# A change to a kernel

A Trainium2 kernel in raw Bass. Each change is traced through the code before it is run; then its result is given, and at the end why.

## The inputs

From the reference program:

~~~python
kernel_name = 'mk_early_fusion_embed_d1_tok_img768_r4_4d7ee8'
~~~

The reference program's inputs, by name, type and shape:

~~~text
x: float32 [16, 3, 224, 224]
x_txt: int32 [16, 512]
L0_tok_W: float32 [768, 192]
L0_tok_b: float32 [192]
L0_tok_cls: float32 [1, 192]
L0_tok_pos_embed: float32 [1, 197, 192]
L0_txt_basin_coords: float32 [32000, 64]
L0_txt_proj_w: float32 [192, 64]
L0_txt_norm_w: float32 [192]
L0_attn_w_key: float32 [512, 192]
L0_attn_w_value: float32 [512, 192]
L0_attn_w_query: float32 [512, 192]
L0_attn_w_gate: float32 [8, 192]
L0_attn_w_out: float32 [192, 512]
L0_ffn_router_w: float32 [192, 8]
L0_ffn_w_gate: float32 [8, 192, 192]
L0_ffn_w_up: float32 [8, 192, 192]
L0_ffn_w_down: float32 [8, 192, 192]
L0_ffn_ws_gate: float32 [192, 768]
L0_ffn_ws_up: float32 [192, 768]
L0_ffn_ws_down: float32 [768, 192]
L0_ffn_sg_w: float32 [192, 1]
L0_ffn_sg_b: float32 [1]
~~~

## The kernel

This version passes the check below. Parts that the changes do not touch are left out, as marked.

~~~python
import concourse.bass as bass
from concourse import mybir
from contextlib import ExitStack
F32 = mybir.dt.float32
F32R = mybir.dt.float32r
BF16 = mybir.dt.bfloat16
I32 = mybir.dt.int32
U32 = mybir.dt.uint32
ACT = mybir.ActivationFunctionType
ALU = mybir.AluOpType
AX = mybir.AxisListType
P = 128
B, T, D = 16, 709, 192
DA, DB = 128, D - 128
NPATCH, SIDE, PX = 196, 14, 16
NTXT, BASIN, VOCAB = 512, 64, 32000
# ... lines 17 to 19 left out
TPAD = NCH * STEP
HB = B // 2
NE, HE, HS = 8, 192, 768
CAP = B * TPAD + P
NTILE = -(-((2 * B * TPAD + NE * (P - 1)) // P) // 4) * 4
DUMMY = NE * CAP
NDUMMY = NTILE - 2 * B * TPAD // P
ROWS = DUMMY + NDUMMY * P
DECAY, WRITE = 0.95, 0.1
LN_EPS, RMS_EPS = 1e-5, 1e-8
def mm(nc, out, pairs, start=True, stop=True):
    for n, (lhsT, rhs) in enumerate(pairs):
        last = nc.tensor.matmul(out, lhsT, rhs, start=start and n == 0, stop=stop and n == len(pairs) - 1)
# ... lines 33 to 38 stand in the diff
    with eng.Fori(peel, n // ring) as i:
        if turn:
            turn(i)
        for u in range(ring):
# ... lines 43 to 48 stand in the diff
def done2(c):
    return c + 3
def free2(c):
    return c + 1
def prepare(nc, I, scratch, W, C):
    hbuf = scratch["hbuf"]
    ctx = ExitStack()
    sems = []
    with ctx:
        def sb(name, shape, dt=F32):
            return ctx.enter_context(nc.sbuf_tensor(name, shape, dt))
# ... lines 60 to 70 left out
        cls_row = sb("cls_row", [B, D])
        pos0_row = sb("pos0_row", [B, D])
        cls_out = sb("cls_out", [B, D])
        zeros = sb("zeros", [P, D])
        projn = sb("projn", [P, 2, 2, BASIN])
        projT = sb("projT", [P, D])
        normw = sb("normw", [P, D])
        ids = sb("ids", [P, B, 4], I32)
        idsf = sb("idsf", [P, B, 4])
        idneg = sb("idneg", [P, B, 4])
        ids_ok = sb("ids_ok", [P, B, 4], U32)
# ... lines 82 to 89 left out
        tmp_i = sb("tmp_i", [P, 1], I32)
        part_i = sb("part_i", [P, 1], I32)
# ... lines 92 to 95 left out
        ps_tT = [pb(f"ps_tT{n}", [P, 512]) for n in range(2)]
# ... lines 97 to 101 left out
        s_small = sem("small_in")
# ... lines 103 to 106 left out
        s_pst = sem("patch_staged")
        s_pout = [sem(f"patch_stored{n}") for n in range(2)]
# ... lines 109 to 114 left out
        s_ident = sem("ident_done")
        s_drow = sem("decay_row")
        s_dcol = sem("decay_column")
        s_projT = sem("projT_product")
        s_projTc = sem("projT_done")
# ... lines 120 to 127 left out
        s_msq = sem("mean_square")
        s_rinv = sem("rms_inverse")
        s_tst = sem("text_staged")
        s_tout = [sem(f"text_stored{n}") for n in range(2)]
# ... lines 132 to 147 left out
        for e0 in (0, 4):
# ... lines 149 to 151 left out
            pieces.append(([(lambda r, q=q: pairs4(r)[q:q + DB, :, 0:HE], wg[DA:D, e0:e0 + 4, :]) for q in (0, 64)]
# ... lines 153 to 173 left out
        def _(sp):
# ... lines 175 to 178 left out
            def small():
                sp.dma_start(bias_bc[:, :], I["L0_tok_b"].partition_broadcast(98)).then_inc(s_small, 16)
                sp.dma_start(posb[:, :, :], pos[0, 1:NPATCH + 1, :].rearrange("(g p) d -> p g d", p=98)).then_inc(s_small, 16)
                sp.dma_start(cls_row[:, :], I["L0_tok_cls"][0, :].partition_broadcast(B)).then_inc(s_small, 16)
                sp.dma_start(pos0_row[:, :], pos[0, 0, :].partition_broadcast(B)).then_inc(s_small, 16)
                sp.dma_start(normw[:, :], I["L0_txt_norm_w"].partition_broadcast(P)).then_inc(s_small, 16)
                for q in range(2):
                    sp.dma_start(projn[:, 0, q, :], I["L0_txt_proj_w"][0:P, :]).then_inc(s_small, 16)
                    sp.dma_start(projn[0:DB, 1, q, :], I["L0_txt_proj_w"][P:D, :]).then_inc(s_small, 16)
                sp.dma_start(W["rw_a"][:, 0:NE], I["L0_ffn_router_w"][0:DA, :]).then_inc(s_small, 16)
                sp.dma_start(W["rw_b"][:, 0:NE], I["L0_ffn_router_w"][DA:D, :]).then_inc(s_small, 16)
                sp.dma_start(W["rw_a"][:, NE:NE + 1], I["L0_ffn_sg_w"][0:DA, :]).then_inc(s_small, 16)
                sp.dma_start(W["rw_b"][:, NE:NE + 1], I["L0_ffn_sg_w"][DA:D, :]).then_inc(s_small, 16)
                sp.dma_start(C["sgb"][:, :], I["L0_ffn_sg_b"].partition_broadcast(P)).then_inc(s_small, 16)
            def images(c, b, r):
                if not (isinstance(c, int) and c < 4):
                    sp.wait_ge(s_pmm, done2(c - 4))
                for s in range(2):
                    for ch in range(3):
                        q = (3 * s + ch) * PX
                        src = I["x"][bass.ds(c, 1), ch, :, :].rearrange("b (n i) w -> (b i) n w", i=PX)
# ... lines 200 to 205 left out
            with sp.Fori(1, B // 4) as i:
                for u in range(4):
                    images(4 * i + u, u, i)
            for u in range(2):
                sp.wait_ge(s_pout[u], 16 * HB + 16)
                sp.wait_ge(s_tout[u], 16 * HB + 16)
# ... lines 212 to 214 left out
        def _(pool):
            nc.gpsimd.memset(zeros[:, :], 0.0).then_inc(s_zero, 1)
            nc.gpsimd.memset(C["ident"][:, :], 0.0).then_inc(s_zero, 1)
# ... lines 218 to 230 left out
            nc.gpsimd.affine_select(out=C["ident"][:, :], in_=C["ident"][:, :], compare_op=ALU.not_equal, fill=1.0,
                                    base=0, pattern=[[-1, P]], channel_multiplier=1).then_inc(s_ident, 1)
            nc.gpsimd.affine_select(out=C["tri"][:, :], in_=C["tri"][:, :], compare_op=ALU.is_ge, fill=1.0,
                                    base=0, pattern=[[-1, P]], channel_multiplier=1).then_inc(s_ident, 1)
            pool.wait_ge(s_idok, 1)
            pool.sem_inc(s_idc, 2)
            pool.sem_inc(s_rinv, 2)
            def gather(c, b, r):
                pool.wait_ge(s_bT, free2(c))
                nc.gpsimd.tensor_copy(idc[b][:, :], ids_ok[:, bass.ds(c, 1), :].rearrange("p a j -> p (a j)")).then_inc(s_idc, 1)
                pool.wait_ge(s_idc, done2(c))
                pool.sem_inc(s_apart, 1)
                for j in range(4):
                    nc.gpsimd.indirect_dma_start(basin[b][:, j, :], None, I["L0_txt_basin_coords"],
                                                 bass.IndirectOffsetOnAxis(ap=idc[b][:, j:j + 1], axis=0)).then_inc(s_bas[b], 16)
            def rms_inverse(c, b, r):
                pool.wait_ge(s_msq, done2(c))
                pool.wait_ge(s_tst, free2(c))
                nc.gpsimd.tensor_tensor(rinv[b][:, :], msq[b][:, :], C["neghalf"][:, 0:4], ALU.pow).then_inc(s_rinv, 1)
            pipeline(pool, B, 2, [(0, gather), (3, rms_inverse)], peel=2)
        @block.scalar
        def _(act):
# ... lines 253 to 259 left out
            act.dma_start(hbuf[T:TPAD, :, :].rearrange("t b d -> b t d"), zeros[:, :].unsqueeze(1)[0:B, :, :].to_broadcast([B, TPAD - T, D])).then_inc(s_zout, 16)
# ... lines 261 to 264 left out
            act.sem_inc(s_bTc, 2)
            act.sem_inc(s_ssq, 2)
# ... lines 267 to 273 left out
            def leads(c, b, r):
                if isinstance(c, int) and c < len(pieces) - 1:
                    lead(c)
            def basin_columns(c, b, r):
                act.wait_ge(s_bT, done2(c))
                act.wait_ge(s_emb, free2(c))
                nc.scalar.activation(basinT[b][:, :, :], ps_tT[b][:, 0:2 * P].rearrange("p (j n) -> p j n", j=2), ACT.Copy).then_inc(s_bTc, 1)
            def squares(c, b, r):
                act.wait_ge(s_emb, done2(c))
                act.wait_ge(s_msq, free2(c))
# ... lines 284 to 287 left out
            def store_patches(c, b, r):
                act.wait_ge(s_pst, done2(c))
                dst = hbuf[1:1 + NPATCH, bass.ds(c, 1), :].rearrange("(g p) b d -> p (g b) d", p=98)
                act.dma_start(dst, pstage[b][:, :, :]).then_inc(s_pout[b], 16)
            def store_text(c, b, r):
                act.wait_ge(s_tst, done2(c))
                dst = hbuf[1 + NPATCH:T, bass.ds(c, 1), :].rearrange("(p j) b d -> p (j b) d", j=4)
                act.dma_start(dst, tstage[b][:, :, :]).then_inc(s_tout[b], 16)
            pipeline(act, B, 2, [(4, store_text), (1, basin_columns), (1, store_patches), (2, squares), (0, leads)], peel=len(pieces) // 2)
            lead(len(pieces) - 1)
        @block.vector
        def _(dve):
            dve.wait_ge(s_iota, 5)
            nc.vector.tensor_scalar(tmp_i[:, :], part_i[:, :], 3, None, ALU.arith_shift_right).then_inc(s_const, 1)
            dve.wait_ge(s_const, 1)
            nc.vector.tensor_copy(s_f[:, :], tmp_i[:, :]).then_inc(s_const, 1)
            dve.wait_ge(s_const, 2)
            nc.vector.tensor_scalar(C["maskf"][:, :, :, :], C["maskf"][:, :, :, :], s_f[:, 0:1], None, ALU.is_gt).then_inc(s_const, 1)
            for s in range(STEP):
                nc.vector.memset(drow[0:1, 0, s * P // STEP:(s + 1) * P // STEP], DECAY ** s)
                last = nc.vector.memset(drow[0:1, 1, :].rearrange("p (a s) -> p a s", s=STEP)[:, :, s:s + 1],
# ... lines 309 to 311 left out
            nc.vector.tensor_copy(C["decay"][:, :], ps_tT[0][:, 0:2]).then_inc(s_const, 1)
# ... lines 313 to 315 left out
            nc.vector.tensor_scalar(idneg[:, :, :], idsf[:, :, :], 0.0, float(VOCAB), ALU.is_lt, ALU.mult).then_inc(s_const, 1)
            dve.wait_ge(s_const, 6)
            nc.vector.tensor_tensor(idsf[:, :, :], idsf[:, :, :], idneg[:, :, :], ALU.add).then_inc(s_const, 1)
            dve.wait_ge(s_const, 7)
            nc.vector.tensor_scalar(ids_ok[:, :, :], idsf[:, :, :], 0.0, float(VOCAB - 1), ALU.max, ALU.min).then_inc(s_idok, 1)
            dve.wait_ge(s_small, 16 * 14)
            nc.vector.tensor_tensor(posb[:, :, :], posb[:, :, :], bias_bc[:, :].unsqueeze(1).to_broadcast([98, 2, D]), ALU.add).then_inc(s_posb, 1)
            nc.vector.tensor_tensor(cls_out[:, :], cls_row[:, :], pos0_row[:, :], ALU.add).then_inc(s_cls, 1)
            dve.wait_ge(s_projT, 1)
            nc.vector.tensor_copy(projT[:, :], ps_tT[1][:, 0:D]).then_inc(s_projTc, 1)
            for u in range(2):
                dve.sem_inc(s_pout[u], 16)
                dve.sem_inc(s_tout[u], 16)
            for s in (s_pst, s_tst, s_msq):
                dve.sem_inc(s, 2)
            dve.wait_ge(s_posb, 1)
            def rest(n):
                whole, hi, lo = split_views(n)
                dve.wait_ge(s_hi, n + 1)
                nc.vector.tensor_tensor(lo, whole, hi.bitcast(F32), ALU.subtract).then_inc(s_lo, 1)
            def rests(c, b, r):
                if isinstance(c, int) and c < len(pieces) - 1:
                    rest(c)
            def stage_patches(c, b, r):
                dve.wait_ge(s_pmm, done2(c))
                dve.wait_ge(s_pout[b], 16 * r + 16)
                nc.vector.tensor_tensor(pstage[b][:, :, :], ps_img[b][0:98, 0:2 * D].rearrange("p (g d) -> p g d", g=2),
                                        posb[:, :, :], ALU.add).then_inc(s_pst, 1)
            def mean_square(c, b, r):
                dve.wait_ge(s_ssq, done2(c))
                dve.wait_ge(s_rinv, free2(c))
                nc.vector.tensor_scalar(msq[b][:, :], ssq[b][:, :], 1.0 / D, RMS_EPS, ALU.mult, ALU.add).then_inc(s_msq, 1)
            def stage_text(c, b, r):
                dve.wait_ge(s_rinv, done2(c))
                dve.wait_ge(s_tout[b], 16 * r + 16)
                for j in range(4):
                    last = nc.vector.scalar_tensor_tensor(
                        out=tstage[b][:, j, :], in0=ps_emb[b][:, j % 2, j // 2 * D:(j // 2 + 1) * D],
                        scalar=rinv[b][:, j:j + 1], in1=normw[:, :], op0=ALU.mult, op1=ALU.mult)
                last.then_inc(s_tst, 1)
            pipeline(dve, B, 2, [(3, stage_text), (0, stage_patches), (0, rests), (2, mean_square)], peel=len(pieces) // 2)
            rest(len(pieces) - 1)
        @block.tensor
        def _(pe):
            pe.wait_ge(s_drow, 1)
# ... lines 361 to 373 stand in the diff
                pe.wait_ge(s_img[b], 96 * r + 96)
                pe.wait_ge(s_pst, free2(c))
                for g in range(2):
                    for j in range(8):
                        px = img[b][:, 7 * g:7 * g + 7, :].rearrange("p n (w j) -> p n w j", j=PX)[:, :, :, j]
# ... lines 379 to 385 stand in the diff
                    last = nc.tensor.transpose(ps_tT[b % 2][:, j * P:(j + 1) * P],
                                               basin[b % 2][:, 2 * j:2 * j + 2, :].rearrange("p j k -> p (j k)"), C["ident"][:, :])
                last.then_inc(s_bT, 1)
            def embed(c, b, r):
                pe.wait_ge(s_bTc, done2(c))
                pe.wait_ge(s_tst, free2(c))
                for j in range(4):
                    last = nc.tensor.matmul(ps_emb[b % 2][:, j % 2, j // 2 * D:(j // 2 + 1) * D],
# ... lines 394 to 400 stand in the diff
    ctx = ExitStack()
    sems = []
    NF = TPAD // P
    TAIL = TPAD - NF * P
    BLK = [P] * NF + [TAIL]
    NB = NF + 1
    SPLIT = [(0, 368), (368, TPAD)]
    PER = 4 + NB
    with ctx:
        def sb(name, shape, dt=F32):
            return ctx.enter_context(nc.sbuf_tensor(name, shape, dt))
# ... lines 412 to 428 left out
        wkT = [sb("wkT_a", [DA, 4, P]), sb("wkT_b", [DB, 4, P])]
        wvT = [sb("wvT_a", [DA, 4, P]), sb("wvT_b", [DB, 4, P])]
        woT = sb("woT", [P, 4, D])
        wgT = [sb("wgT_a", [DA, NH]), sb("wgT_b", [DB, NH])]
        x0T = [sb("x0T_a", [DA, TPAD]), sb("x0T_b", [DB, TPAD])]
# ... lines 434 to 461 left out
        ident = C["ident"]
        hb = scratch["hbuf"]
        @block.sync
        def _(sp):
# ... lines 466 to 470 left out
            sp.dma_start(wo[0:DB, 1, :], I["L0_attn_w_out"][P:D, :]).then_inc(s_w, 16)
# ... lines 472 to 477 left out
            for h in range(NH):
# ... lines 479 to 483 left out
                if h == 1:
                    sp.dma_start(columns[DA:D, 0:c0, :], kqT_b[0:DB, :, :].rearrange("d (c s) h -> d c (s h)", s=STEP)).then_inc(s_tab, 16)
                if h == 3:
                    sp.dma_start(columns[DA:D, c0:NCH, :], kqT_b[DB:P, 0:TPAD - c0 * STEP, :].rearrange("d (c s) h -> d c (s h)", s=STEP)).then_inc(s_tab, 16)
# ... lines 488 to 495 left out
        def _(act):
            act.wait_ge(s_wTp, 1)
            for n, wT in enumerate((wkT[0], wkT[1], wvT[0], wvT[1])):
                r = DA if n % 2 == 0 else DB
# ... lines 500 to 503 left out
            nc.scalar.activation(wgT[1][:, :], ps[6][0:DB, NH:2 * NH], ACT.Copy).then_inc(s_wT, 1)
# ... lines 505 to 533 left out
        def _(dve):
# ... lines 535 to 545 left out
            nc.vector.tensor_scalar(vare[:, :], mv[:, :, 1], LN_EPS, None, ALU.add).then_inc(s_var, 1)
# ... lines 547 to 557 left out
            nc.vector.tensor_scalar(gscale[:, 0:NF, :], gsc[:, 0:NF, :], 1.0, C["decay"][:, 1:2], ALU.add, ALU.mult).then_inc(s_gs, 1)
            nc.vector.tensor_scalar(gscale[0:TAIL, NF, :], gsc[0:TAIL, NF, :], 1.0, C["decay"][0:TAIL, 1:2], ALU.add, ALU.mult).then_inc(s_gs, 1)
            dve.wait_ge(s_gs, 2)
            for h in range(NH):
                for half, (a, b) in enumerate(SPLIT):
                    fill, r0 = 4 * h + 2 * half + 1, DB * half
                    dve.wait_ge(s_bank, fill + 1)
                    nc.vector.tensor_copy(kqT_b[r0:r0 + DB, 0:b - a, h], ps[4 + fill % 4][r0:r0 + DB, 0:b - a]).then_inc(s_evD, 1)
            for h in range(NH):
# ... lines 567 to 569 left out
                for k in range(1, NB, 2):
# ... lines 571 to 574 left out
                    nc.vector.tensor_scalar(r[0:n, k, D:2 * D], bank[0:n, D:2 * D], gscale[0:n, k, h:h + 1], None, ALU.mult).then_inc(s_evD, 1)
        @block.tensor
        def _(pe):
# ... lines 578 to 587 left out
            nc.tensor.transpose(ps[6][0:DB, NH:2 * NH], wgt[:, DA:D], ident[0:NH, 0:NH]).then_inc(s_wTp, 1)
# ... lines 589 to 637 left out
def tokens(nc, I, scratch, C, W):
    ctx = ExitStack()
    sems = []
    with ctx:
        def sb(name, shape, dt=F32):
            return ctx.enter_context(nc.sbuf_tensor(name, shape, dt))
        def ring(name, shape, dt=F32):
# ... lines 645 to 714 left out
        ident = C["ident"]
# ... lines 716 to 720 left out
        def _(sp):
# ... lines 722 to 738 left out
            for b in range(RING):
                sp.sem_inc(s_h2_out[b], 16)
                sp.sem_inc(s_x2T_out[b], 32)
# ... lines 742 to 746 left out
        def _(pool):
            pool.sem_inc(s_rs, RING)
# ... lines 749 to 764 left out
            def scatter(c, b, r):
                pool.wait_ge(s_slot, done(c))
                pool.wait_ge(s_x2r, done(c))
                pool.sem_inc(s_apart_pool, 1)
# ... lines 769 to 775 left out
        def _(act):
            for s in (s_x1T, s_x2T, s_x2r, s_Ms, s_x1, s_hx, s_x2):
                act.sem_inc(s, RING)
# ... lines 779 to 783 left out
            def x2_columns(c, b, r):
# ... lines 785 to 787 left out
                nc.scalar.activation(x2b[b][:, :], ps_x2[0:DB, 2 * P:4 * P], ACT.Copy).then_inc(s_x2T, 1)
# ... lines 789 to 814 left out
            def x1_columns(c, b, r):
# ... lines 816 to 818 left out
                nc.scalar.activation(x1b[b][:, :], ps_x1[0:DB, 2 * P:4 * P], ACT.Copy).then_inc(s_x1T, 1)
# ... lines 820 to 822 left out
        def _(dve):
# ... lines 824 to 827 left out
            for s in (s_nb1, s_nb2, s_st1, s_ag1, s_ve1, s_sc, s_M, s_h2, s_st2, s_ag2, s_ve2, s_lg, s_mx, s_ix,
                      s_oh, s_ohs, s_ld, s_pb8, s_prod, s_slf, s_slot):
                dve.sem_inc(s, RING)
# ... lines 831 to 834 left out
            def moments1(c, b, r):
                dve.wait_ge(s_st1, done(c))
                dve.sem_inc(s_apart_dve, 1)
                nc.vector.bn_aggr(mv1[b][:, 0, :], st1[b][:, 0, :])
                nc.vector.bn_aggr(mv1[b][:, 1, :], st1[b][:, 1, :]).then_inc(s_ag1, 1)
            def variance1(c, b, r):
                dve.wait_ge(s_ag1, done(c))
                dve.wait_ge(s_rs, free(c))
                nc.vector.tensor_scalar(vp[b][:, 0:2], mv1[b][:, :, 1], LN_EPS, None, ALU.add).then_inc(s_ve1, 1)
            def shift1(c, b, r):
# ... lines 845 to 847 left out
                nc.vector.scalar_tensor_tensor(out=nb1[b][:, :], in0=mv1[b][:, :, 0], scalar=-1.0, in1=rp[b][:, 0:2],
                                               op0=ALU.mult, op1=ALU.mult).then_inc(s_nb1, 1)
            def shift2(c, b, r):
                dve.wait_ge(s_rs, done(c + NORM2))
                dve.wait_ge(s_x2, free(c))
                nc.vector.scalar_tensor_tensor(out=nb2[b][:, :], in0=mv2[b][:, :, 0], scalar=-1.0,
                                               in1=rp[(b + NORM2) % RING][:, 2:4],
                                               op0=ALU.mult, op1=ALU.mult).then_inc(s_nb2, 1)
            def masked(c, b, r):
                dve.wait_ge(s_scp, done(c))
                nc.vector.tensor_tensor(sc[b][:, :], ps_sc[:, 0:2 * P], C["maskf"][:, :, :, :].rearrange("p a s b -> p (a s b)"),
                                        ALU.mult).then_inc(s_sc, 1)
            def state(c, b, r):
# ... lines 861 to 866 left out
                nc.vector.scalar_tensor_tensor(out=Mb[n][:, :], in0=ps_m[0:DB, D:2 * D], scalar=c16, in1=Msb[b][:, :],
                                               op0=ALU.mult, op1=ALU.add).then_inc(s_M, 1)
            def residual(c, b, r):
# ... lines 870 to 873 left out
                nc.vector.scalar_tensor_tensor(out=h2[b][:, :, :], in0=ps_o[:, 0:2 * D].rearrange("p (a d) -> p a d", a=2),
                                               scalar=C["decay"][:, 0:1], in1=hx[b][:, :, :],
                                               op0=ALU.mult, op1=ALU.add).then_inc(s_h2, 1)
# ... lines 877 to 880 left out
            def moments2(c, b, r):
                dve.wait_ge(s_st2, done(c))
                dve.sem_inc(s_apart_dve, 1)
                nc.vector.bn_aggr(mv2[b][:, 0, :], st2[b][:, 0, :])
                nc.vector.bn_aggr(mv2[b][:, 1, :], st2[b][:, 1, :]).then_inc(s_ag2, 1)
            def variance2(c, b, r):
                dve.wait_ge(s_ag2, done(c))
                dve.wait_ge(s_rs, free(c + NORM2))
                nc.vector.tensor_scalar(vp[(b + NORM2) % RING][:, 2:4], mv2[b][:, :, 1], LN_EPS, None, ALU.add).then_inc(s_ve2, 1)
# ... lines 890 to 892 left out
            def highest(c, b, r):
                dve.wait_ge(s_lg, done(c))
                dve.sem_inc(s_apart_dve, 1)
                nc.vector.max(mx[b][:, 0, :], lg[b][:, 0, 0:NE])
                nc.vector.max(mx[b][:, 1, :], lg[b][:, 1, 0:NE]).then_inc(s_mx, 1)
            def chosen(c, b, r):
                dve.wait_ge(s_mx, done(c))
                dve.sem_inc(s_apart_dve, 1)
                nc.vector.max_index(ix[b][:, 0, :], mx[b][:, 0, :], lg[b][:, 0, 0:NE])
                nc.vector.max_index(ix[b][:, 1, :], mx[b][:, 1, :], lg[b][:, 1, 0:NE]).then_inc(s_ix, 1)
                nc.vector.tensor_tensor(C["pre"][:, bass.ds(2 * c, 2), 0:1], mx[b][:, :, 0:1], mx[b][:, :, 1:2], ALU.subtract)
                nc.vector.tensor_scalar(C["pre"][:, bass.ds(2 * c, 2), 1:2], lg[b][:, :, NE:NE + 1], C["sgb"][:, 0:1], None, ALU.add)
# ... lines 905 to 910 left out
            def onehot_sum(c, b, r):
                dve.wait_ge(s_oh, done(c))
                pair = oh[b][:, :, :].rearrange("p (a k) e -> p a k e", k=2)
                nc.vector.tensor_tensor(ohs[b][:, :, :], pair[:, :, 0, :], pair[:, :, 1, :], ALU.add).then_inc(s_ohs, 1)
            def load_chunk(c, b, r):
                dve.wait_ge(s_ohs, done(c))
                nc.vector.tensor_tensor(ldc[b][:, :], ohs[b][:, 0, :], ohs[b][:, 1, :], ALU.add).then_inc(s_ld, 1)
            def load_sum(c, b, r):
                n = (b + 1) % RING
                dve.wait_ge(s_ld, 2 * c + RING + 1)
                nc.vector.tensor_tensor(ld[n][:, :], ld[b][:, :], ldc[b][:, :], ALU.add).then_inc(s_ld, 1)
            def bases(c, b, r):
                dve.wait_ge(s_posp, done(c))
                nc.vector.tensor_tensor(pb8[b][:, :, :], ps_pos[:, 0:2 * NE].rearrange("p (a e) -> p a e", a=2),
                                        C["ebase"][:, :].unsqueeze(1).to_broadcast([P, 2, NE]), ALU.add).then_inc(s_pb8, 1)
            def chosen_bases(c, b, r):
                dve.wait_ge(s_pb8, done(c))
                nc.vector.tensor_tensor(prod[b][:, :, :].rearrange("p (a k) e -> p a k e", k=2),
                                        oh[b][:, :, :].rearrange("p (a k) e -> p a k e", k=2),
                                        pb8[b][:, :, :].unsqueeze(2).to_broadcast([P, 2, 2, NE]), ALU.mult).then_inc(s_prod, 1)
# ... lines 931 to 933 left out
            def slots(c, b, r):
                dve.wait_ge(s_slf, done(c))
                nc.vector.tensor_copy(C["slots"][:, bass.ds(c, 1), :].rearrange("p c k -> p (c k)"), slf[b][:, :])
                if not (isinstance(r, int) and r == 0):
                    dve.wait_ge(s_scat[b], 64 * r)
                nc.vector.tensor_copy(slu[b][:, :], slf[b][:, :]).then_inc(s_slot, 1)
            pipeline(dve, NCH, RING, [(1, shift1), (5, shift2), (7, load_chunk), (4, residual), (7, load_sum), (0, stats1),
# ... lines 941 to 947 left out
        def _(pe):
            for s in (s_x1Tp, s_scp, s_om, s_mp, s_x2Tp, s_lgp, s_posp):
                pe.sem_inc(s, RING)
            pe.wait_ge(s_init, 1)
            def columns(out, x, s):
                for half in range(2):
                    nc.tensor.transpose(out[:, half * P:(half + 1) * P], x[:, half, 0:DA], ident[:, :])
                    last = nc.tensor.transpose(out[0:DB, (2 + half) * P:(3 + half) * P], x[:, half, DA:D], ident[:, :])
# ... lines 956 to 974 left out
            def writes(c, b, r):
# ... lines 976 to 978 left out
                mm(nc, ps_m[0:DB, D:2 * D], [(kqvo[b][:, DA:D], kqvo[b][:, D:2 * D])]).then_inc(s_mp, 1)
# ... lines 980 to 997 left out
                                              (C["ones"][:, :], ld[b][:, :])]).then_inc(s_posp, 1)
            pipeline(pe, NCH, RING, [(7, positions), (6, logits), (2, scores), (2, writes), (1, x1_transposes), (5, x2_transposes),
                                (3, attend)], peel=3)
    nc.clear_and_free_semaphores(sems)
    nc.all_engine_barrier()
# ... lines 1003 to 1008 stand in the diff
    ctx = ExitStack()
    sems = []
    with ctx:
        def sb(name, shape, dt=F32):
            return ctx.enter_context(nc.sbuf_tensor(name, shape, dt))
# ... lines 1014 to 1024 left out
        padu = sb("padu", [P, NE], U32)
        nti = sb("nti", [P, NE], I32)
        ntf = sb("ntf", [P, NE])
        ends = sb("ends", [1, NE])
        tno = sb("tno", [1, NTILE])
        past = sb("past", [1, NE, NTILE])
# ... lines 1031 to 1040 stand in the diff
        xc = pair("xc", [P, 3, P], F32R)
        sg = pair("sg", [P, HE])
        hm = pair("hm", [P, HE])
        hs2 = pair("hs2", [P, 2 * HE], F32R)
        hc = pair("hc", [P, 3, P], F32R)
        y = [sb(f"y_{n}", [P, D]) for n in range(TURN)]
# ... lines 1047 to 1050 left out
        s_cntp, s_step, s_iota, s_pad, s_padded, s_rows, s_table = (sem(n) for n in
                                                            ("count_product", "table_step", "tile_numbers", "pad_rows", "padded", "tile_rows", "table"))
        s_zrow = sem("zero_row")
        s_x_in = [sem(f"x_in{n}") for n in range(TURN)]
        s_y_out = [sem(f"y_out{n}") for n in range(TURN)]
# ... lines 1056 to 1065 left out
        def _(pool):
            nc.gpsimd.iota(tno[:, :], pattern=[[1, NTILE]], base=0, channel_multiplier=0,
# ... lines 1068 to 1071 left out
            for e in range(NE):
                nc.gpsimd.indirect_dma_start(scratch["xs"], bass.IndirectOffsetOnAxis(ap=padu[:, e:e + 1], axis=0),
                                             zrow[:, :], None).then_inc(s_padded, 16)
            pool.wait_ge(s_padded, 16 * NE)
            pool.sem_inc(s_xl, TURN)
# ... lines 1077 to 1079 left out
            pipeline(pool, NTILE, TURN, [(0, x_rest)])
        @block.sync
        def _(sp):
            for n in range(TURN):
                sp.sem_inc(s_y_out[n], 16)
            sp.wait_ge(s_padded, 16 * NE)
            sp.wait_ge(s_rows, 1)
            def load(t, b, r):
                if not (isinstance(t, int) and t < TURN):
                    sp.wait_ge(s_xl, tile_done(t - TURN))
                row = sp.value_load(tile_row[0:1, bass.ds(t, 1)], min_val=0, max_val=ROWS - P)
                sp.dma_start(xt[b][:, :], scratch["xs"][bass.ds(row, P), :]).then_inc(s_x_in[b], 16)
            def store(t, b, r):
                sp.wait_ge(s_y, tile_done(t))
                sp.dma_start(scratch["ys"][bass.ds(t * P, P), :], y[b][:, :]).then_inc(s_y_out[b], 16)
            pipeline(sp, NTILE, TURN, [(8, store), (0, load)], peel=2)
            for n in range(TURN):
                sp.wait_ge(s_y_out[n], 16 * (NTILE // TURN) + 16)
        @block.scalar
        def _(act):
            for s in (s_xh, s_sg, s_hh, s_hc, s_y1):
                act.sem_inc(s, TURN)
# ... lines 1102 to 1121 left out
            pipeline(act, NTILE, TURN, [(3, h_lead), (0, x_lead), (2, silu), (5, y_copy), (4, h_copy)], peel=2)
        @block.vector
        def _(dve):
            n = [0]
            def step(ins):
                n[0] += 1
                ins.then_inc(s_step, 1)
                dve.wait_ge(s_step, n[0])
            step(nc.vector.tensor_copy(ident_r[:, :], C["ident"][:, :]))
            dve.wait_ge(s_cntp, 1)
            step(nc.vector.tensor_copy(cnt[:, :], ps_xT[0][:, 0:NE]))
            step(nc.vector.tensor_tensor(padf[:, :], cnt[:, :], C["ebase"][:, :], ALU.add))
            nc.vector.tensor_scalar(padu[:, :], padf[:, :], C["partf"][:, 0:1], None, ALU.add).then_inc(s_pad, 1)
            step(nc.vector.tensor_scalar(nti[:, :], cnt[:, :], float(P - 1), None, ALU.add))
            step(nc.vector.tensor_scalar(nti[:, :], nti[:, :], P.bit_length() - 1, None, ALU.arith_shift_right))
            step(nc.vector.tensor_copy(ntf[:, :], nti[:, :]))
            step(nc.vector.tensor_copy(ends[:, :], ntf[0:1, :]))
            for e in range(1, NE):
                step(nc.vector.tensor_tensor(ends[:, e:e + 1], ends[:, e:e + 1], ends[:, e - 1:e], ALU.add))
            step(nc.vector.tensor_scalar(C["jump"][:, :], ntf[:, :], -float(P), float(CAP), ALU.mult, ALU.add))
            dve.wait_ge(s_iota, 1)
            step(nc.vector.tensor_tensor(past[:, :, :], tno[:, :].unsqueeze(1).to_broadcast([1, NE, NTILE]),
                                         ends[:, :].unsqueeze(2).to_broadcast([1, NE, NTILE]), ALU.is_ge))
            step(nc.vector.tensor_tensor(leap[:, :, :], past[:, :, :], C["jump"][0:1, :].unsqueeze(2).to_broadcast([1, NE, NTILE]), ALU.mult))
            step(nc.vector.reduce_sum(rf[:, :], leap[:, :, :].rearrange("p e t -> p t e"), AX.X))
            step(nc.vector.scalar_tensor_tensor(out=rf[:, :], in0=tno[:, :], scalar=float(P), in1=rf[:, :], op0=ALU.mult, op1=ALU.add))
            nc.vector.tensor_copy(tile_row[:, :], rf[:, :]).then_inc(s_rows, 1)
            step(nc.vector.reduce_sum(ef[:, :], past[:, :, :].rearrange("p e t -> p t e"), AX.X))
            nc.vector.memset(efp[:, :, :], 0.0)
            step(nc.vector.memset(pack[:, :], 0.0))
            step(nc.vector.tensor_scalar(efp[:, 2:2 + NTILE // TURN, :].rearrange("p q f -> p (q f)"), ef[:, :],
                                         float(NE - 1), None, ALU.min))
# ... lines 1154 to 1162 stand in the diff
                dve.wait_ge(s_xT, tile_done(t))
                dve.wait_ge(s_gu, tile_done(t - 2))
                nc.vector.tensor_copy(xc[b % 2][:, :, :].rearrange("p a n -> p (a n)"), ps_xT[b % 2][:, 0:3 * P]).then_inc(s_xc, 1)
            def hidden(t, b, r):
                dve.wait_ge(s_sg, tile_done(t))
                dve.wait_ge(s_hl, tile_done(t - 2))
                nc.vector.tensor_tensor(hm[b % 2][:, :], sg[b % 2][:, :], ps_gu[b % 2][:, HE:2 * HE], ALU.mult).then_inc(s_hm, 1)
# ... lines 1170 to 1172 left out
            def y_add(t, b, r):
                dve.wait_ge(s_y1, tile_done(t))
                nc.vector.tensor_tensor(y[b][:, :], ps_y[b % 2][:, D:2 * D], y[b][:, :], ALU.add).then_inc(s_y, 1)
            pipeline(dve, NTILE, TURN, [(3, h_rest), (6, y_add), (1, x_copy), (2, hidden)], peel=2)
        @block.tensor
        def _(pe):
            mm(nc, ps_xT[0][:, 0:NE], [(C["ones"][:, :], C["load"][:, :])]).then_inc(s_cntp, 1)
            for s in (s_xT, s_gu, s_hT, s_yp):
                pe.sem_inc(s, TURN)
            pe.wait_ge(s_table, 1)
# ... lines 1183 to 1187 left out
                mm(nc, out, [(x[:, 0, :], wa[0][:, at]), (x[:, 0, :], wa[1][:, at]), (x[:, 2, :], wa[0][:, at]),
                             (x[:, 1, :], wb[0][:, at]), (x[:, 1, :], wb[1][:, at])]).then_inc(s, 1)
            def x_columns(t, b, r):
                pe.wait_ge(s_xl, tile_done(t))
                pe.wait_ge(s_xc, tile_done(t - 2))
                columns(ps_xT[b % 2], xs2[b % 2], s_xT)
# ... lines 1194 to 1206 stand in the diff
            def h_columns(t, b, r):
                pe.wait_ge(s_hl, tile_done(t))
# ... lines 1209 to 1215 stand in the diff
                nc.tensor.matmul(out[:, 0:2 * D], x[:, 0, :], W["dn_a"][:, bass.ds(e * (2 * D), 2 * D)], start=True, stop=False)
                nc.tensor.matmul(out[:, 0:2 * D], x[:, 1, :], W["dn_b"][:, bass.ds(e * (2 * D), 2 * D)], start=False, stop=False)
                nc.tensor.matmul(out[:, 0:D], x[:, 2, :], W["dn_a"][:, bass.ds(e * (2 * D), D)], start=False, stop=True).then_inc(s_yp, 1)
            pipeline(pe, NTILE, TURN, [(GATE_UP, gate_up), (1, x_columns), (DOWN, down), (4, h_columns)], peel=2,
                     turn=load_experts)
    nc.clear_and_free_semaphores(sems)
    nc.all_engine_barrier()
def combine(nc, scratch, C, W, out):
# ... lines 1224 to 1226 left out
    with ctx:
        def sb(name, shape, dt=F32):
            return ctx.enter_context(nc.sbuf_tensor(name, shape, dt))
        def ring(name, shape, dt=F32):
# ... lines 1231 to 1268 left out
        def at(dram, c):
            return dram[bass.ds(c, 1)].rearrange("c a b -> (c a) b")
# ... lines 1271 to 1273 left out
        def _(sp):
            def loads(c, b, r):
                sp.wait_ge(s_xl, free(c))
                sp.dma_start(xa[b][:, :], at(scratch["x2T"], c)[0:DA, :]).then_inc(s_x_in[b], 16)
                for q in (0, DB):
                    sp.dma_start(xb[b][q:q + DB, :], at(scratch["x2T"], c)[DA:D, :]).then_inc(s_x_in[b], 16)
                sp.wait_ge(s_o1, free(c))
                sp.dma_start(h2[b][:, :, :].rearrange("p a d -> p (a d)"), at(scratch["h2"], c)).then_inc(s_h2_in[b], 16)
            def store(c, b, r):
                sp.wait_ge(s_o, done(c))
                steps = T - c * STEP if isinstance(c, int) and c == NCH - 1 else STEP
                for half in range(2):
                    dst = out.rearrange("(k a) t d -> a t k d", a=2)[half, bass.ds(c * STEP, steps), :, :]
                    sp.dma_start(dst, oo[b][0:steps * HB, half, :]).then_inc(s_o_out[b], 16)
            for b in range(RING):
                sp.sem_inc(s_o_out[b], 32)
            pipeline(sp, NCH, RING, [(0, loads), (5, store)], peel=2)
# ... lines 1291 to 1293 left out
        def _(pool):
            pool.sem_inc(s_slu, RING)
            pool.wait_ge(s_gidx, 1)
            def gather(c, b, r):
                pool.wait_ge(s_o, free(c))
                nc.gpsimd.tensor_copy(slu[b][:, :], gidx[:, bass.ds(c, 1), :].rearrange("p c k -> p (c k)")).then_inc(s_slu, 1)
                pool.wait_ge(s_slu, done(c))
                pool.sem_inc(s_apart, 1)
                for j in range(4):
                    nc.gpsimd.indirect_dma_start(yy[b][:, j, :], None, scratch["ys"],
                                                 bass.IndirectOffsetOnAxis(ap=slu[b][:, j:j + 1], axis=0)).then_inc(s_y_in[b], 16)
            pipeline(pool, NCH, RING, [(0, gather)])
        @block.scalar
        def _(act):
            nc.scalar.activation(th[:, :, :], C["pre"][:, :, :], ACT.Tanh, scale=0.5).then_inc(s_th, 1)
            act.sem_inc(s_xh, RING)
            for s in (s_sg, s_ph):
                act.sem_inc(s, MP)
            def x_lead(c, b, r):
                act.wait_ge(s_x_in[b], 48 * r + 48)
                act.wait_ge(s_g, done3(c - RING, MP - 1) if not isinstance(c, int) or c >= RING else 1)
# ... lines 1315 to 1329 left out
        def _(dve):
            for s in (s_xl, s_o1, s_ob, s_o2, s_o):
                dve.sem_inc(s, RING)
            for s in (s_pm, s_pl):
                dve.sem_inc(s, MP)
# ... lines 1335 to 1346 left out
            nc.vector.tensor_scalar(gg[:, :, 1:2], th[:, :, 0:1], -0.5, 0.5, ALU.mult, ALU.add).then_inc(s_gs, 1)
            dve.wait_ge(s_gs, 1)
            nc.vector.tensor_tensor(C["gates"][:, :, 0:2], gg[:, :, :], beta[:, :].unsqueeze(2).to_broadcast([P, 2 * NCH, 2]),
                                    ALU.mult).then_inc(s_gates, 1)
            dve.wait_ge(s_gates, 1)
            def x_rest(c, b, r):
                dve.wait_ge(s_xh, done(c))
                nc.vector.tensor_tensor(xal[b][:, :], xa[b][:, :], xah[b][:, :].bitcast(F32), ALU.subtract)
                nc.vector.tensor_tensor(xbh[b][DB:P, :], xb[b][DB:P, :], xbh[b][DB:P, :].bitcast(F32), ALU.subtract).then_inc(s_xl, 1)
            def hiddens(c, b, r):
                for m in range(MP + 1):
                    if m < MP:
                        dve.wait_ge(s_sg, done3(c, m))
                        dve.wait_ge(s_pl, done3(c - 1, m))
                        nc.vector.tensor_tensor(pm[m][:, :], sg[m][:, :], ps_u[m][:, :], ALU.mult).then_inc(s_pm, 1)
# ... lines 1362 to 1393 left out
        def _(pe):
            pe.sem_inc(s_g, MP)
            pe.sem_inc(s_d, RING)
# ... lines 1397 to 1422 left out
def launch_program(nc, I, out):
# ... lines 1424 to 1433 left out
    with ctx:
        def sb(name, shape, dt=F32):
            return ctx.enter_context(nc.sbuf_tensor(name, shape, dt))
# ... lines 1437 to 1442 left out
        C = {"ident": sb("ident", [P, P]), "tri": sb("tri", [P, P], BF16), "ones": sb("ones", [P, P], BF16),
# ... lines 1444 to 1472 left out
~~~

## The check

Each version is built for the chip and then run in the instruction-level simulator with its race detector on. The run must end, and the outputs must be finite and agree with the reference within bounds. A version can fail by a data race, a semaphore race, a deadlock, NaN or inf, wrong values, a read of memory that it has not written, or a refusal by the build. The simulator fills memory that was never written with NaN and refuses most reads of bytes that still belong to an earlier tile.

## Change 1, to the kernel above

~~~diff
--- before.py
+++ after.py
@@ -33,6 +33,8 @@
     return last
 def pipeline(eng, n, ring, stages, peel=1, turn=None):
     for s in range(ring * peel):
+        if turn and s % ring == 0:
+            turn(s // ring)
         for lag, body in stages:
             if s >= lag:
                 body(s - lag, (s - lag) % ring, (s - lag) // ring)
@@ -43,6 +45,8 @@
             for lag, body in stages:
                 body(ring * i + u - lag, (u - lag) % ring, i + (u - lag) // ring)
     for s in range(n, n + max(lag for lag, _ in stages)):
+        if turn and s % ring == 0:
+            turn(s // ring)
         for lag, body in stages:
             if s - lag < n:
                 body(s - lag, (s - lag) % ring, (s - lag) // ring)
@@ -361,13 +365,8 @@
             for k in range(2):
                 last = nc.tensor.matmul(ps_tT[0][:, k:k + 1], drow[0:1, k, :], one1[:, :], start=True, stop=True)
             last.then_inc(s_dcol, 1)
-            pe.wait_ge(s_small, 16 * 14)
-            pe.wait_ge(s_ident, 2)
-            nc.tensor.transpose(ps_tT[1][:, 0:P], projn[:, 0, :, :].rearrange("p q k -> p (q k)"), C["ident"][:, :])
-            nc.tensor.transpose(ps_tT[1][:, P:D], projn[0:DB, 1, :, :].rearrange("p q k -> p (q k)"), C["ident"][0:DB, 0:DB]).then_inc(s_projT, 1)
             pe.wait_ge(s_tokw, 96)
             pe.wait_ge(s_const, 4)
-            pe.wait_ge(s_projTc, 1)
             for s in (s_pmm, s_bT, s_emb):
                 pe.sem_inc(s, 2)
             def patches(c, b, r):
@@ -379,7 +378,16 @@
                         last = nc.tensor.matmul(ps_img[b % 2][0:98, g * D:(g + 1) * D], px, tokw[:, j, :],
                                                 start=j == 0, stop=j == 7)
                 last.then_inc(s_pmm, 1)
+            def projection(c, b, r):
+                if isinstance(c, int) and c == 0:
+                    pe.wait_ge(s_small, 16 * 14)
+                    pe.wait_ge(s_ident, 2)
+                    nc.tensor.transpose(ps_tT[1][:, 0:P], projn[:, 0, :, :].rearrange("p q k -> p (q k)"), C["ident"][:, :])
+                    nc.tensor.transpose(ps_tT[1][:, P:D], projn[0:DB, 1, :, :].rearrange("p q k -> p (q k)"),
+                                        C["ident"][0:DB, 0:DB]).then_inc(s_projT, 1)
             def basin_transposes(c, b, r):
+                if isinstance(c, int) and c == 1:
+                    pe.wait_ge(s_projTc, 1)
                 pe.wait_ge(s_bas[b % 2], 64 * (2 * r + b // 2) + 64)
                 pe.wait_ge(s_bTc, free2(c))
                 for j in range(2):
@@ -394,7 +402,7 @@
                                             basinT[b % 2][j % 2 * BASIN:(j % 2 + 1) * BASIN, j // 2, :],
                                             projT[j % 2 * BASIN:(j % 2 + 1) * BASIN, :], start=True, stop=True)
                 last.then_inc(s_emb, 1)
-            pipeline(pe, B, 4, [(1, basin_transposes), (0, patches), (2, embed)])
+            pipeline(pe, B, 4, [(1, basin_transposes), (0, patches), (0, projection), (2, embed)])
     nc.clear_and_free_semaphores(sems)
     nc.all_engine_barrier()
 def attention_tables(nc, I, scratch, C):
@@ -1003,6 +1011,7 @@
 GATE_UP, DOWN = 2, 5
 FIELDS = 7
 TURN = 4
+TURNS = NTILE // TURN + 2
 def tile_done(t):
     return t + 1 + TURN
 def experts(nc, scratch, C, W):
@@ -1031,10 +1040,9 @@
         leap = sb("leap", [1, NE, NTILE])
         ef = sb("ef", [1, NTILE])
         rf = sb("rf", [1, NTILE])
-        tile_e = sb("tile_e", [1, NTILE], I32)
-        efp = sb("efp", [1, 2 + NTILE // TURN, TURN])
-        pack = sb("pack", [1, NTILE // TURN])
-        turn_e = sb("turn_e", [1, NTILE // TURN], I32)
+        efp = sb("efp", [1, 2 + TURNS, TURN])
+        pack = sb("pack", [1, TURNS])
+        turn_e = sb("turn_e", [1, TURNS], I32)
         tile_row = sb("tile_row", [1, NTILE], I32)
         xt = [sb(f"xt_{n}", [P, D]) for n in range(TURN)]
         xs2 = pair("xs2", [P, 2 * D], F32R)
@@ -1154,9 +1162,8 @@
             for k in reversed(range(FIELDS)):
                 q, f = divmod(2 * TURN - DOWN + k, TURN)
                 step(nc.vector.scalar_tensor_tensor(out=pack[:, :].unsqueeze(2), in0=pack[:, :].unsqueeze(2), scalar=float(NE),
-                                                    in1=efp[:, q:q + NTILE // TURN, f:f + 1], op0=ALU.mult, op1=ALU.add))
-            step(nc.vector.tensor_copy(turn_e[:, :], pack[:, :]))
-            nc.vector.tensor_scalar(tile_e[:, :], ef[:, :], float(NE - 1), None, ALU.min).then_inc(s_table, 1)
+                                                    in1=efp[:, q:q + TURNS, f:f + 1], op0=ALU.mult, op1=ALU.add))
+            nc.vector.tensor_copy(turn_e[:, :], pack[:, :]).then_inc(s_table, 1)
             for s in (s_xc, s_hm, s_hl, s_y):
                 dve.sem_inc(s, TURN)
             def x_copy(t, b, r):
@@ -1194,13 +1201,11 @@
             held = []
             def load_experts(i):
                 held[:] = [pe.value_load(turn_e[0:1, bass.ds(i, 1)], min_val=0, max_val=NE ** FIELDS - 1)]
-            def expert(t, b, lag):
-                if isinstance(t, int):
-                    return pe.value_load(tile_e[0:1, bass.ds(t, 1)], min_val=0, max_val=NE - 1)
+            def expert(b, lag):
                 field = (b + lag) % TURN + DOWN - lag
                 return (held[0] >> (3 * field)) & (NE - 1)
             def gate_up(t, b, r):
-                e = expert(t, b, GATE_UP)
+                e = expert(b, GATE_UP)
                 pe.wait_ge(s_xc, tile_done(t))
                 pe.wait_ge(s_hm, tile_done(t - 2))
                 product(ps_gu[b % 2][:, 0:2 * HE], xc[b % 2], W["gu_a"], W["gu_b"], bass.ds(e * (2 * HE), 2 * HE), s_gu)
@@ -1209,7 +1214,7 @@
                 pe.wait_ge(s_hc, tile_done(t - 2))
                 columns(ps_hT[b % 2], hs2[b % 2], s_hT)
             def down(t, b, r):
-                e = expert(t, b, DOWN)
+                e = expert(b, DOWN)
                 pe.wait_ge(s_hc, tile_done(t))
                 pe.wait_ge(s_y, tile_done(t - 2))
                 x, out = hc[b % 2], ps_y[b % 2]
~~~

### Trace

1. The diff, in its order.
- `pipeline`, peel loop: calls `turn(s // ring)` whenever `s % ring == 0`.
- `pipeline`, closing loop: the same call for the drain steps.
- `prepare`, PE prologue: removes the waits on `s_small` and `s_ident`, the two transposes into `ps_tT[1]` with their `s_projT` increment, and `pe.wait_ge(s_projTc, 1)`.
- New stage `projection`: holds those waits and transposes for c == 0. `basin_transposes` gains a wait on `s_projTc` for c == 1.
- Stage list: `[(1, basin_transposes), (0, patches), (0, projection), (2, embed)]`.
- `TURNS = NTILE // TURN + 2`. `tile_e` goes; `efp`, `pack` and `turn_e` grow by two turns.
- DVE table code: the pack slices use `TURNS`, and the copy to `turn_e` now increments `s_table`.
- `expert(b, lag)` always unpacks `held[0]`; `gate_up` and `down` call it so.

2. Turn calls. With ring 4 and peel 2, the peel calls `turn(0)` at s = 0 and `turn(1)` at s = 4. The loop calls `turn(i)` for i from 2 to NTILE//4 - 1. The largest PE lag is 5, so the drain runs s = NTILE .. NTILE+4. NTILE is rounded to a multiple of 4, so the calls come at s = NTILE and NTILE+4, with indices NTILE//4 and NTILE//4 + 1. The last valid index of `turn_e` is TURNS - 1 = NTILE//4 + 1. The index fits exactly. Only the PE pipeline of `experts` is seen passing `turn`, and other callers keep `None`.

3. Does the packed table hold the right tile for the peel and the drain? `q, f = divmod(2 * TURN - DOWN + k, TURN)` gives flat position 3 + k within `efp`, plus 4 per turn. Tile t is written at flat position 8 + t, so field k of turn i is tile 4i + k - 5.
- For gate_up at s = 4i + u, field is u + 3, giving tile 4i + u - 2 = s - 2.
- For down, field is u, giving tile s - 5.
- First trip: s = 2, u = 2, field 5, tile 0. Last: s = NTILE + 4, turn NTILE//4 + 1, u = 0, field 0, tile NTILE - 1.

All match the stage's t.

4. Bounds and initialisation of `efp`. For k = 6, 3 + 6 = 9 gives q = 2, f = 1, so the slice is 2 : 2 + TURNS, the full second dimension. For k = 0, q = 0. `nc.vector.memset(efp[:, :, :], 0.0)` covers the two added turns, and `memset(pack...)` covers the longer pack. Fields outside the tiles are zero, and no stage consumes them. The largest pack value is 8^7 - 1 = 2097151, below 2^24, so the fp32 arithmetic that the Trainium skill's VectorE page describes is exact. `(NE - 1)` = 7 and the 3-bit shift agree with NE = 8.

5. Who orders `turn_e` before its first read? The copy carries `.then_inc(s_table, 1)`, and the PE has `pe.wait_ge(s_table, 1)` ahead of its pipeline. The last pack step passes through `step(...)`, which waits for `s_step`, before the copy. That closes. Removing `tile_e` frees more than the growth of the three other tables, so space is not in question.

6. Now the moved projection. Does `embed` read `projT` too early? At s = 2 the stage order is basin_transposes(1), patches(2), projection(2), embed(0). basin_transposes(1) has waited on `s_projTc`, so embed(0) comes after the projT copy. Writes to `ps_tT[1]`: basin_transposes(0) uses `ps_tT[0]`, and basin_transposes(1), the first to use `ps_tT[1]`, waits. With ring 4 and peel 1, c = 0, 1, 2 are Python integers for that stage, so the conditions hold. In the loop, `isinstance(c, int)` is false for loop values and projection emits nothing. Data order along these paths is sound.

7. The waits left in front of the moved block. At s = 0 the PE runs patches(0) first, then projection(0), since `for lag, body in stages` follows list order and basin_transposes has lag 1. patches(0) issues `pe.wait_ge(s_img[b], 96 * r + 96)` and then `pe.wait_ge(s_pst, free2(c))`. `free2(0)` is 1. Who brings `s_pst` to 1?

8. Increments of `s_pst`. `for s in (s_pst, s_tst, s_msq): dve.sem_inc(s, 2)` is the starting credit. The later increment is in `stage_patches`, on the same DVE queue, and that waits for `s_pmm` from patches. The consumer `store_patches` waits `done2(c)` = c + 3, that is 3 after the first stage_patches, so the starting credit is exactly 2 and comes from that one DVE line. An additional early increment in a line left out would break that count.

9. What precedes that credit on the DVE? The printed lines read, without a gap: `dve.wait_ge(s_projT, 1)`, then `nc.vector.tensor_copy(projT[:, :], ps_tT[1][:, 0:D]).then_inc(s_projTc, 1)`, then the increments of `s_pout` and `s_tout`, then the `s_pst` credit. So the DVE grants the credit only after `s_projT` has reached 1.

10. Who raises `s_projT`? Its increment sits on the second transpose, now in projection(0), behind patches(0) on the PE's own stream. The PE stands at `s_pst >= 1` with `s_pst` = 0, and the DVE stands at `s_projT >= 1` with `s_projT` = 0. Neither can move. In the earlier text the transposes came before the pipeline, so the DVE was released before patches(0) asked for the credit.

11. Could anything free the pair? Each engine has its own instruction stream and synchronises only through semaphores, as the Trainium skill's architecture page states. The reordering that its TensorE page describes pulls weight loads ahead of matmuls, and does not carry the transposes past a sequencer wait. The image load is not the blocker: `images(0..3)` on the sync queue skip their `s_pmm` wait for c < 4.

12. Weighing. The expert-table change is consistent in index, range and ordering. The projection move forms a two-engine cycle, PE on `s_pst` and DVE on `s_projT`, at the first pipeline step of the first phase, and on every schedule. No race is found ahead of it, and outputs are never reached. The forecast is a deadlock.

Verdict before the run: it deadlocks (chance of passing: 3 in 100).

### Result

The version deadlocked.

~~~text
DeadlockException: Deadlock detected!
simulate(): machine quiescent with 42 timeline(s) still parked — deadlock:
  core 0 I-298: parked on SemWait { wait: SyncWait { sync_type: semaphore, id: 132, ant_name: Some("basinT_product"), wait_mode: sem_ge_imm, wait_value: Some(3), wait_reg: None }, receive_overhead_ns: 35 }
  core 0 I-431: parked on SemWait { wait: SyncWait { sync_type: semaphore, id: 132, ant_name: Some("basinT_product"), wait_mode: sem_ge_imm, wait_value: Some(3), wait_reg: None }, receive_overhead_ns: 4 }
  core 0 I-699: parked on SemWait { wait: SyncWait { sync_type: semaphore, id: 125, ant_name: Some("projT_product"), wait_mode: sem_ge_imm, wait_value: Some(1), wait_reg: None }, receive_overhead_ns: 7 }
  core 0 I-7584: parked on SemWait { wait: SyncWait { sync_type: semaphore, id: 112, ant_name: Some("patch_product"), wait_mode: sem_ge_reg, wait_value: None, wait_reg: Some("SP_tmp_103") }, receive_overhead_ns: 0 }
  core 0 I-893: parked on SemWait { wait: SyncWait { sync_type: semaphore, id: 113, ant_name: Some("patch_staged"), wait_mode: sem_ge_imm, wait_value: Some(1), wait_reg: None }, receive_overhead_ns: 29 }
[cut]
~~~

## Trying a fix

Steps 7 to 10 found this fault: `patch_staged` at 1 is `patches(0)` on the PE, `projT_product` at 1 is the DVE before its `s_pst` credit. A repair must grant that credit first; swapping the PE stages would undo the requested order.

~~~diff
--- before.py
+++ after.py
@@ -326,6 +326,4 @@
             nc.vector.tensor_tensor(posb[:, :, :], posb[:, :, :], bias_bc[:, :].unsqueeze(1).to_broadcast([98, 2, D]), ALU.add).then_inc(s_posb, 1)
             nc.vector.tensor_tensor(cls_out[:, :], cls_row[:, :], pos0_row[:, :], ALU.add).then_inc(s_cls, 1)
-            dve.wait_ge(s_projT, 1)
-            nc.vector.tensor_copy(projT[:, :], ps_tT[1][:, 0:D]).then_inc(s_projTc, 1)
             for u in range(2):
                 dve.sem_inc(s_pout[u], 16)
@@ -333,4 +331,6 @@
             for s in (s_pst, s_tst, s_msq):
                 dve.sem_inc(s, 2)
+            dve.wait_ge(s_projT, 1)
+            nc.vector.tensor_copy(projT[:, :], ps_tT[1][:, 0:D]).then_inc(s_projTc, 1)
             dve.wait_ge(s_posb, 1)
             def rest(n):
~~~

`patches(0)` passes on the early credit, `projection(0)` raises `s_projT`, and the DVE then copies `projT` and stages. Each credit keeps its size and still precedes the DVE's later increments, so no count changes. `basin_transposes(1)` still waits for `s_projTc` before `ps_tT[1]` is overwritten and before `embed(0)` reads `projT`. No space is added. The remaining risk is a fault in left-out lines or in the expert tables, hidden so far. Chance of passing: 88 in 100.

The patched version passed the check.

The run confirms that the early credit ends the deadlock and that the rest of change 1 passes in the simulator; the patched version was not run on a chip. The patch cures the fault, with no wait added and no part of the change given up. "A repair must grant that credit first" is false: listing `(0, projection)` before `(0, patches)` would also open the cycle, at the cost of the order that the change chose.

## Why change 1 failed

The rule comes from the code's waits: a starting credit is worth nothing to an engine if the engine that is to grant it stands, ahead of the grant, at a wait which the first engine satisfies only after it has passed its own wait for that credit. In the passing kernel the transposes stood before the pipeline, so the DVE was released before the PE asked for credit. The Trainium skill's architecture page says that engines synchronise only through semaphores, so a chip would hang as well; not run.

The trace in hindsight. The decisive steps are 7 to 10. A phrase in step 4 is false: the slice `2 : 2 + TURNS` for k = 6 reaches the end of the second dimension of `efp` but is not the full dimension, which starts at 0; the bound still holds. Recounted: turn indices run to NTILE//4 + 1, the last entry of `turn_e`; flat start 8 - 5 = 3, reaching 9 for k = 6; 8^7 - 1 = 2097151. Step 8 excludes an early `s_pst` increment in left-out lines only by the count; the park at 1 shows that none arrived. Steps 2 to 6 found the table change and the `projT` ordering sound; the deadlocked run stopped before the experts phase, and the patched version, which keeps those lines, supports them in the simulator.

To carry over. When a producer moves later in its engine's stream, as from a prologue into a pipeline stage, list what its consumer engine still has to issue behind the wait on it, starting credits included, and check that nothing which now stands ahead of the producer needs one of those, directly or through another engine.
